# Self-attention, group norm, modulated deformable convolution and batch norm on eight images

A Trainium2 kernel in raw Bass, and a series of changes to it. Each change is traced through the code, then its result is given.

Each batch iteration runs 64 attention steps: the PE computes `scores`, the ACT writes their exponentials into one of four `P32` slots, the DVE and Pool take turns writing the low halves to `PL`, and the PE accumulates `pv` into two `O` banks of `R6`. Projection, group norm, offset prediction and 18 deformable sampling units follow, and batch norm closes the kernel. Small side products, called chunks, go through two alternating PSUM banks `G`; many of them already prepare queries, keys, values and row maxima for the next image. Every chunk has a place in a shared list, and `Section.at` turns its name into the counts that the engines await on `chunk_full`, `act_read` and `dve_read`. Further semaphores such as `p_exp`, `pv_done`, `o_norm` and `max_ready` order the remaining buffers.

## The inputs

The reference program's inputs, by name, type and shape:

~~~text
x: float32 [8, 384, 32, 32]
L0_conv_w_qkv: float32 [1152, 384]
L0_conv_w_proj: float32 [384, 384]
L0_conv_b_proj: float32 [384]
L1_conv_proj_w: float32 [384, 384, 3, 3]
L1_conv_proj_b: float32 [384]
L1_conv_off_w: float32 [18, 384, 3, 3]
L1_conv_off_b: float32 [18]
L1_conv_mask_w: float32 [9, 384, 3, 3]
L1_conv_mask_b: float32 [9]
L1_conv_gamma: float32 [384]
L1_conv_beta: float32 [384]
~~~

## The kernel

This version passes the check below. Parts that the changes do not touch are left out, as marked.

~~~python
import concourse.bass as bass
from concourse import mybir
from contextlib import ExitStack
import numpy as np
BATCH, CH, HW, PIX = 8, 384, 32, 1024
PART = 128
CT = CH // PART
HEADS, HD = 8, 48
PAIRS = HEADS // 2
HEAD_B = 64
PAIR_ROWS = HEAD_B + HD
QK_COLS = PAIR_ROWS + 1
GN_GROUPS = 32
GN_EPS, BN_EPS = 1e-5, 1e-5
TAPS, KX, KY = 9, 3, 3
MAX_OFF = HW // 4
NEAR_OFF = 3
OFF_CH = 3 * TAPS
LO_ROW, GRID_ROW = 32, 64
ONES_ROW = GRID_ROW + 2 * TAPS
CONV_TILES = PART // LO_ROW
HALF = 512
QT = PIX // PART
TILE_ROWS = HW // QT
VCOL = 2 * HD + 1
SCALE = HD ** -0.5
W_SCALE = 256.0
W_UN = 1.0 / W_SCALE
MAX_ROW, MAX_UNIT = HD, 16.0
P_BUFS, LAG = 4, 2
PAD = HW + 2
STEPS = HEADS * QT
UNITS = 2 * TAPS
BOX_R, BOX_C = 8, 16
BOX_Y, BOX_X = HW // BOX_R, HW // BOX_C
BOXES = BOX_Y * BOX_X
HALF_ROWS = HALF // HW
UNIT_COUNT = 8
HX_COLS = 400
CONVS = 3 * CT * CT
M_COLS = 1120
def unit(u):
    half, tap = divmod(u, TAPS)
    return (half,) + divmod(tap, KY)
def column_window(u, g, reach):
    kx = unit(u)[1]
    return max(0, BOX_C * g + 1 - kx - reach), min(HW, BOX_C * (g + 1) + 1 - kx + reach)
# ... lines 48 to 74 left out
def per_unit(reach):
    return 4 if reach == NEAR_OFF else 8
def ring(reach):
    return 4 if reach == NEAR_OFF else 2
def weight(reach):
    return UNIT_COUNT // per_unit(reach)
def ahead(u, c, reach):
    return divmod(u * per_unit(reach) + c + ring(reach), per_unit(reach))
GROUPS_AT, SHIFT_AT = 18, 20
STATS_AT = {4 + 2 * n: n for n in range(2 * CT)}
NORM_AT = {24: 0, 32: 1, 40: 2}
TRANSPOSE_AT = {38: ("oT", 0, 0), 39: ("oT", 0, 1), 54: ("oT", 1, 0), 55: ("oT", 1, 1), 61: ("oT", 2, 0)}
BIAS_AT = {12: (0,), 13: (1,), 14: (2,)}
Y_AT, Y_STATS_AT = TAPS + 1, TAPS + 2
READERS = {"v": "AD", "qk": "AD", "max": "D", "maxT": "A", "gn": "D", "oT": "AD", "proj": "D", "comb": "AD",
           "pos": "A", "mask": "D", "reach": "D", "hx": "A", "hy": "D"}
QK = [("qk", i, w, h) for i in range(PAIRS) for w in range(2) for h in range(2)]
MAXIMA = [("max", i, n) for i in range(PAIRS) for n in range(4 * QT)]
DRAIN = QK[0:3]
GN_FILL = QK[3:5]
POS_FILL = [("v", n) for n in range(6)]
HX_FILL = [("v", 6), ("v", 7)]
def slot_fills():
    samples, convs, maxima, made = [[] for _ in range(UNITS)], [[] for _ in range(UNITS)], list(MAXIMA), list(QK[5:])
    convs[0] = made[:3]
    made = made[3:]
    due = []
    for u in range(1, UNITS):
        samples[u], maxima = maxima[:4], maxima[4:]
        convs[u], due = due, []
        convs[u] += made[:2]
        made = made[2:]
        count = 2 if u < 5 else 4
        convs[u] += maxima[:count]
        maxima = maxima[count:]
        due = [("maxT", n[1]) for n in samples[u] + convs[u] if n[0] == "max" and n[2] == 4 * QT - 1]
    if maxima or made or due != [("maxT", PAIRS - 1)]:
        raise ValueError("all chunks must have a slot")
    return samples, convs
SAMPLE_FILL, CONV_FILL = slot_fills()
def beside(u, start):
    fills = CONV_FILL[u] if start else []
    if u + 2 >= UNITS:
        return fills
    return [("pos", u + 2)] + fills[:1] + [("mask", u + 2)] + fills[1:]
def spots(n):
    return ([2, 6] + [13 + 13 * k // max(1, n - 2) for k in range(n - 2)])[:n]
def step_chunks(s, start):
    out = [TRANSPOSE_AT[s]] if s in TRANSPOSE_AT else []
    return out + ([("gn", 0)] if start and s == GROUPS_AT else [])
def with_readers(names):
    return [(n, READERS[n[0]], 1) for n in names]
# ... lines 127 to 162 left out
START = start_chunks()
BEFORE_TAPS, LAST_BEFORE = batch_chunks(True), batch_chunks(False)
if (len(BEFORE_TAPS) + len(tap_chunks(NEAR_OFF, True))) % 2:
    BEFORE_TAPS = [(("pass", ""), "", 1)] + BEFORE_TAPS
PER_BATCH = BEFORE_TAPS + tap_chunks(NEAR_OFF, True)
def reads(chunks, who):
    return sum(w for _, r, w in chunks if (r != "" if who == "F" else who in r))
class Section:
    def __init__(self, chunks, before, batch=0):
        self.chunks, self.follows, self.start = chunks, bool(before), len(before)
        self.index = {n: g for g, (n, _, _) in enumerate(chunks)}
        self.base = {w: batch * reads(PER_BATCH, w) + reads(before, w) for w in "FAD"}
    def at(self, name, who):
        return self.base[who] + reads(self.chunks[:self.index[name] + 1], who)
    def bank(self, name):
        return (self.start + self.index[name]) % 2
# ... lines 179 to 183 left out
def start_section():
    return Section(START, [])
def before_taps(b, final=False):
    return Section(LAST_BEFORE if final else BEFORE_TAPS, START, b)
def tap_section(b, reach, final=False):
    return Section(tap_chunks(reach, not final), START + (LAST_BEFORE if final else BEFORE_TAPS), b)
# ... lines 190 to 193 left out
DVE_STEPS = [s for s in range(STEPS) if s % 2 == 0]
POOL_STEPS = [s for s in range(STEPS) if s not in DVE_STEPS]
START_LINKS, BATCH_LINKS = 3, 19
GN_LINKS = 3
PER_M = UNITS * UNIT_COUNT
PER_P = UNITS * CT
PER_HATS, PER_SPLIT_HATS = UNITS, UNITS - 1
BOTH = HEAD_B + OFF_CH
def build(nc, x, wqk, wv, wp, wd, wc, bias_p, bias_c, bias_d, gamma, beta, c16, grid, c32, out, x1_d, y_d):
    fp32, fp16, bf16 = mybir.dt.float32, mybir.dt.float16, mybir.dt.bfloat16
    ALU, ACT, AX = mybir.AluOpType, mybir.ActivationFunctionType, mybir.AxisListType
    ctx = ExitStack()
    with ctx:
        def sb(name, shape, dt):
            return ctx.enter_context(nc.sbuf_tensor(name, shape, dt))
        def sem(name):
            return ctx.enter_context(nc.semaphore(name))
        X1 = sb("X1", [128, CT, PIX], fp32)
        XA = sb("XA", [128, CT, 2, PIX], fp16)
        XB = sb("XB", [128, 2, CT, PIX], fp16)
        XP = sb("XP", [128, 2, CT, PAD, PAD], fp16)
        QK4 = sb("QK4", [128, 4, PAIRS, PIX], fp16)
        QH, QL, KH, KL = [QK4[:, n, :, :] for n in range(4)]
        VS = sb("VS", [128, QT, HEADS, VCOL + 1], fp16)
        P32 = sb("P32", [128, P_BUFS, PIX], fp32)
        PL = sb("PL", [128, P_BUFS, PIX], fp16)
        TAPW = CT * CH
        WALL = sb("WALL", [128, (2 * TAPS + 2) * TAPW], fp16)
        WQK = sb("WQK", [128, 2, CT, 2 * PAIRS, QK_COLS], fp16)
        WP = sb("WP", [128, 2, CT, CH], fp16)
        WC = sb("WC", [128, CT * TAPS, 2 * OFF_CH], fp16)
        SEL = sb("SEL", [128, 2 * TAPS + BOX_Y + BOX_X + 1, 128], fp16)
        C32 = sb("C32", [128, 128 + 128 + HEAD_B + 6], fp32)
        BIAS = sb("BIAS", [128, 4, CT], fp32)
        CBIAS = sb("CBIAS", [128, 2], fp32)
        MXP = sb("MXP", [128, 2, 2 * QT, 2], fp32)
        MX = sb("MX", [128, 2 * QT], fp32)
        MR = sb("MR", [2 * QT, 128], fp16)
        ORS = sb("ORS", [128, QT], fp32)
        ST6 = sb("ST6", [128, 6, 6], fp32)
        MV = sb("MV", [128, 2], fp32)
        GM = sb("GM", [128, 8], fp32)
        BST = sb("BST", [128, CT, 2 * BATCH, 6], fp32)
        BMV = sb("BMV", [128, CT, 2], fp32)
        BSC = sb("BSC", [128, 4, CT], fp32)
        POSS = sb("POSS", [128, PIX], fp16)
        RMX = sb("RMX", [128, 1], fp32)
        FAR = sb("FAR", [1, 2], mybir.dt.int32)
        FMX = sb("FMX", [1, 2], fp32)
        XR = XA[:, :, :, :].rearrange("p t a n -> p (t a n)").bitcast(fp32).rearrange("p (t n) -> p t n", t=CT)
        XN = P32[:, 0:CT, :]
        CV = P32[:, CT, :]
        TV = P32[:, CT, :]
        PHL = P32[:, 0:CT, :].bitcast(fp16).rearrange("p t n -> p (t n)") \
            .rearrange("p (b a t n) -> p b a t n", b=2, a=2, t=CT)
        PLF = PL[:, :, :].rearrange("p a n -> p (a n)")
        HX = PLF[:, 0:8 * HX_COLS].bitcast(fp32).rearrange("p (b g n) -> p b g n", b=2, g=BOX_X)
        H16 = PLF[:, 8 * HX_COLS:8 * HX_COLS + HALF]
        HL = sb("HL", [128, 2, HALF], fp16)
        XT = XB[:, :, :, :].rearrange("p a t n -> p (a t n)").rearrange("p (a j c) -> p a j c", a=2, j=BOXES)
        ON = XP[:, :, :, :, :].rearrange("p a t h w -> p (a t h w)")[:, 0:2 * CT * PIX].bitcast(fp32) \
            .rearrange("p (q c) -> p q c", q=QT)
        YS = XP[:, :, :, :, :].rearrange("p a t h w -> p (a t h w)")[:, 0:2 * CT * PIX].bitcast(fp32) \
# ... lines 257 to 259 left out
        CLIP, MSK = M32[0:BOTH, 0:HALF], M32[0:BOTH, HALF:2 * HALF]
        MHL = sb("MHL", [128, 2, M_COLS], fp16)
        WDH, WDL, WVO = 0, TAPS * TAPW, 2 * TAPS * TAPW
        SELP, SELM, SELY, SELX, ZERO = 0, TAPS, 2 * TAPS, 2 * TAPS + BOX_Y, 2 * TAPS + BOX_Y + BOX_X
        IDENT, GMAT, CMB, COL = C32[:, 0:128], C32[:, 128:256], C32[:, 256:256 + HEAD_B], 256 + HEAD_B
        IS_POS, IS_MASK, NEG_POS, IS_LO, MHALF, MAX_UNITS = [C32[:, COL + n:COL + n + 1] for n in range(6)]
        G = [ctx.enter_context(nc.psum_tensor(f"G{n}", [128, HALF], fp32)) for n in range(2)]
        R6 = ctx.enter_context(nc.psum_tensor("R6", [128, 6, HALF], fp32))
        ST = [R6[:, 2 * n:2 * n + 2, :].rearrange("p a n -> p (a n)") for n in range(2)]
        O = [R6[:, 4 + n, 0:QT * (HD + 1)].rearrange("p (q d) -> p q d", q=QT) for n in range(2)]
# ... lines 270 to 289 left out
        conv_read = sem("conv_read")
        x_split = sem("x_split")
        x_biased = sem("x_biased")
        xph_ready = sem("xph_ready")
        xpl_ready = sem("xpl_ready")
        max_ready = sem("max_ready")
        maxrow_in = sem("maxrow_in")
        scores_full = sem("scores_full")
        p_exp = sem("p_exp")
        p_low_dve = sem("p_low_dve")
        p_low_pool = sem("p_low_pool")
        pv_done = sem("pv_done")
        o_norm = sem("o_norm")
# ... lines 303 to 343 left out
        START_PIECES = CT + 1
# ... lines 345 to 355 left out
        NP = len(pieces)
        QKF = QK4[:, :, :, :].rearrange("p a i n -> p (a i n)")
# ... lines 358 to 360 left out
        XS = len(x_ring)
        FINAL = [BATCH - 1] + list(range(BATCH - 1))
        def YF(k):
            if k % 4 == 0:
                return YS[:, :, :].rearrange("p t n -> p (t n)")
            return WALL[:, (k % 4 - 1) * 2 * CT * PIX:k % 4 * 2 * CT * PIX].bitcast(fp32)
        def XF(k):
            return x_ring[k % XS]
        X1F, YSF = x_ring[0], YS[:, :, :].rearrange("p t n -> p (t n)")
        SELF = SEL[:, :, :].rearrange("p a n -> p (a n)")
        START_NAMES = [n for n, _, _ in START]
        def cols_of(h):
            return slice(h * HALF, (h + 1) * HALF)
        def high_view(s):
            return P32[:, s % P_BUFS, :].bitcast(bf16).rearrange("p (n two) -> p n two", two=2)[:, :, 1]
        def slot(u, c, reach):
            size = M_COLS // ring(reach)
            return (u * per_unit(reach) + c) % ring(reach) * size
        def in_boxes(a):
            return a.rearrange("p (g y x) -> p g y x", g=BOX_X, x=BOX_C)
        def inside(a):
            return a[:, 1:HW + 1, 1:HW + 1].rearrange("p y (g x) -> p g y x", g=BOX_X)
        def tap_sections(eng, b, final):
            near, far = [tap_section(b, reach, final) for reach in (NEAR_OFF, MAX_OFF)]
            near.base = far.base = {w: eng.snap(v) for w, v in near.base.items()}
            return {NEAR_OFF: near, MAX_OFF: far}
# ... lines 387 to 394 left out
            def load_x(b):
                sp.dma_start(X1F, x[bass.ds(b, 1), :, :].rearrange("a p n -> (a p) n")).then_inc(x_in, 16)
            def load_next(b):
                sp.dma_start(XR.rearrange("p t n -> p (t n)"),
                             x[bass.ds(b, 1), :, :].rearrange("a p n -> (a p) n")).then_inc(xa_in, 16)
# ... lines 400 to 422 left out
            def x1_done(b, final):
                sp.wait_ge(dve_read, before_taps(b, final).at(("proj", CT - 1, 1), "D"))
# ... lines 425 to 452 left out
        def _(pool):
            XPV = XP[:, :, :, :, :].rearrange("p a t h w -> p (a t) h w")
            def group_rstd(count):
                pool.wait_ge(gn_var, count)
                pool.tensor_tensor(GM[:, 4:5], GM[:, 3:4], MHALF, ALU.pow).then_inc(gn_rstd, 1)
            wqk_cols = WQK[:, :, :, :, :].rearrange("p a t m n -> p (a t m) n")
            pool.memset(wqk_cols[:, :, HD:HEAD_B], 0.0)
            pool.memset(wqk_cols[:, :, PAIR_ROWS:QK_COLS], 0.0)
            pool.memset(POSS[:, :], 0.0)
            pool.memset(CBIAS[:, :], 0.0)
            pool.memset(RMX[:, :], 0.0)
            pool.memset(VS[:, :, :, 2 * HD:2 * HD + 1], 1.0).then_inc(cleared, 1)
            pool.memset(FMX[:, :], 0.0).then_inc(y_out, 16)
            pool.wait_ge(consts_in, 16 * 9)
            group_rstd(1)
            def batch(b, final):
                for s in POOL_STEPS:
                    pool.wait_ge(p_exp, b * STEPS + s + 1)
                    pool.tensor_tensor(PL[:, s % P_BUFS, :], P32[:, s % P_BUFS, :], high_view(s),
                                       ALU.subtract).then_inc(p_low_pool, 1)
                    if not final and s == GROUPS_AT + 1:
                        group_rstd(b * 2 + 2)
                pool.wait_ge(chunk_full, before_taps(b, final).at(("oT", CT - 1, 1), "F"))
                zeros = SEL[:, ZERO, 0:PAD].unsqueeze(1).to_broadcast([128, 2 * CT, PAD])
                pool.tensor_tensor(XPV[:, :, 0, :], zeros, zeros, ALU.add)
                pool.memset(XPV[:, :, PAD - 1, :], 0.0)
                for e in (0, PAD - 1):
                    last = pool.memset(XPV[:, :, 1:HW + 1, e], 0.0)
                last.then_inc(border_zero, 1)
                group_rstd(b * 2 + (2 if final else 3))
                def hat_halves(u, split_0, read_count):
                    v, low = TV[:, cols_of(u % 2)], H16
                    pool.wait_ge(dve_read, read_count)
                    pool.tensor_tensor(low, v, IS_LO.to_broadcast([128, HALF]), ALU.mult).then_inc(hats_scaled, 1)
                    pool.wait_ge(hats_scaled, split_0 + u)
                    pool.tensor_tensor(HL[:, u % 2, :], v, low, ALU.subtract).then_inc(hl_ready, 1)
                pool.wait_ge(reach_known, b + 1)
                pool.tensor_tensor(FMX[:, 1:2], FMX[:, 0:1], FMX[:, 0:1], ALU.add)
                far = pool.value_load(FAR[0:1, 0:1])
                secs = tap_sections(pool, b, final)
                m_0 = pool.snap(b * PER_M)
                split_0 = pool.snap(b * PER_SPLIT_HATS)
                mask_1 = pool.snap(before_taps(b, final).at(("mask", 1), "D"))
                def taps(reach):
                    sec = secs[reach]
                    def split_m(u, c):
                        o, cols = slot(u, c, reach), made(u, reach)[c][4]
                        pool.wait_ge(m_high, m_0 + (u * per_unit(reach) + c + 1) * weight(reach))
                        pool.tensor_tensor(MHL[:, 1, o:o + cols], M32[:, o:o + cols], MHL[:, 0, o:o + cols],
                                           ALU.subtract).then_inc(m_low, weight(reach))
                    for c in range(ring(reach)):
                        split_m(0, c)
                    hat_halves(1, split_0, mask_1)
                    for u in range(UNITS):
                        for c in range(per_unit(reach)):
                            nu, nc = ahead(u, c, reach)
                            if nu < UNITS:
                                split_m(nu, nc)
                        if u + 2 < UNITS:
                            hat_halves(u + 2, split_0, sec.at(("mask", u + 2), "D"))
                by_reach(pool, far, taps)
# ... lines 514 to 527 left out
        def _(act):
            def chunk(sec, name):
                act.wait_ge(chunk_full, sec.at(name, "F"))
                return G[sec.bank(name)]
            def split_piece(n):
                act.wait_ge(stage_in[n % 3], 16 * (n // 3 + 1))
                for k, (hi, lo) in enumerate(pieces[n][2]):
                    last = act.activation(hi, staged(n, k), ACT.Copy, scale=W_SCALE)
                last.then_inc(w_high, 1)
# ... lines 537 to 543 left out
            def bias_residual(t):
                act.activation(X1[:, t, :], X1[:, t, :], ACT.Identity, bias=BIAS[:, 0, t:t + 1]).then_inc(x_biased, 1)
            def read_chunk(name, sec, b):
                if name[0] == "v":
                    act.activation(VS[:, name[1], :, HD:2 * HD],
                                   chunk(sec, name)[:, 0:CH].rearrange("p (h d) -> p h d", d=HD),
                                   ACT.Copy, scale=W_UN).then_inc(act_read, 1)
                if name[0] == "qk":
                    _, i, w, h = name
                    ps = chunk(sec, name)
                    if w == 0:
                        act.activation(QH[0:PAIR_ROWS, i, cols_of(h)], ps[0:PAIR_ROWS, :], ACT.Copy,
                                       scale=W_UN).then_inc(act_read, 1)
                    else:
                        act.activation(KH[0:QK_COLS, i, cols_of(h)], ps[0:QK_COLS, :], ACT.Identity,
                                       bias=MAX_UNITS[0:QK_COLS, :], scale=W_UN).then_inc(act_read, 1)
                if name[0] == "oT":
                    act.activation(XB[:, 0, name[1], cols_of(name[2])], chunk(sec, name)[:, :],
                                   ACT.Copy).then_inc(act_read, 1)
                if name[0] == "maxT":
                    ps = chunk(sec, name)
                    if not (isinstance(b, int) and b == 0 and name[1] == 0):
                        act.wait_ge(maxrow_in, b * 32 * PAIRS + 32 * name[1])
                    act.activation(MR[:, :], ps[0:2 * QT, 0:128], ACT.Copy,
                                   scale=-1.0 / MAX_UNIT).then_inc(act_read, 1)
            act.wait_ge(cleared, 1)
            for n in range(START_PIECES):
                split_piece(n)
            act.wait_ge(consts_in, 16 * 9)
            act.wait_ge(half_bias, 1)
            act.wait_ge(gn_shift, 1)
            for t in range(CT):
                next_halves(t, 0)
            act.wait_ge(x_in, 16)
            for t in range(CT):
                bias_residual(t)
            sec, n = start_section(), START_PIECES
            for name in START_NAMES:
                read_chunk(name, sec, 0)
                if name[0] in ("v", "qk") and n < NP:
                    split_piece(n)
                    n += 1
            def batch(b, final):
                sec = before_taps(b, final)
                for s in range(STEPS):
                    act.wait_ge(scores_full, b * STEPS + s + 1)
                    if s >= P_BUFS:
                        act.wait_ge(pv_done, b * STEPS + s - P_BUFS + 1)
                    act.activation(P32[:, s % P_BUFS, :], ST[s % 2], ACT.Exp, scale=SCALE).then_inc(p_exp, 1)
                    for name in step_chunks(s, not final):
                        read_chunk(name, sec, b)
# ... lines 595 to 606 left out
                for t in range(CT):
# ... lines 608 to 610 left out
                    act.wait_ge(xn_ready, b * 3 + t + 1)
                    act.activation(inside(XP[:, 0, t]), in_boxes(XN[:, t, :]), ACT.Copy).then_inc(xph_ready, 1)
                    if t == 0 and not final:
                        read_chunk(GN_FILL[1], sec, b + 1)
                for t in range(CT):
                    act.wait_ge(xt_full, b * CT + t + 1)
                    for k in range(2):
                        act.activation(XT[:, 0, 4 * k:4 * k + 4, t * 128:(t + 1) * 128],
                                       R6[:, t % 2 * 2 + k, :].rearrange("p (j c) -> p j c", j=4),
                                       ACT.Copy).then_inc(xt_high, 1)
                for h in range(2):
                    act.wait_ge(conv_full, b * 2 + h + 1)
                    act.activation(CV[:, cols_of(h)], R6[:, 4 + h, :], ACT.Copy).then_inc(conv_read, 1)
                if not final:
                    read_chunk(POS_FILL[0], sec, b + 1)
                act.wait_ge(dve_read, sec.at(("comb",), "D"))
                act.activation(MSK, chunk(sec, ("comb",))[0:BOTH, :], ACT.Tanh, bias=CBIAS[0:BOTH, 1:2],
                               scale=0.5).then_inc(act_read, 1)
                def hats(ps, u, read_count):
                    v = TV[:, cols_of(u % 2)]
                    act.activation(v, ps[:, :], ACT.Abs, bias=NEG_POS).then_inc(act_read, 1)
                    act.wait_ge(act_read, read_count)
                    act.activation(v, v, ACT.Relu, bias=1.0, scale=-1.0).then_inc(hat_ready, 1)
                for u in range(2):
# ... lines 635 to 652 left out
                def taps(reach):
# ... lines 654 to 675 left out
                    for u in range(UNITS):
# ... lines 677 to 685 left out
                        for t in range(CT):
                            act.activation(PHL[:, u % 2, 0, t, :], R6[:, t, :], ACT.Copy).then_inc(p_hi, 1)
                        for name in beside(u, not final):
                            if name[0] == "pos":
                                ps = chunk(sec, name)
                                if u == 0:
                                    act.wait_ge(first_hats, hats_0)
                                else:
                                    act.wait_ge(hl_ready, split_0 + u)
                                hats(ps, u + 2, sec.at(name, "A"))
                            else:
                                read_chunk(name, sec, b + 1)
                        if not final:
                            if u in BIAS_AT and BIAS_AT[u][0] == 0:
                                act.wait_ge(x_in, b * 16 + 32)
                            for t in BIAS_AT.get(u, ()):
                                bias_residual(t)
                by_reach(act, far, taps)
                sec = secs[NEAR_OFF]
# ... lines 705 to 723 left out
        def _(dve):
            chained = [0, 0]
            def chain_from(base):
                chained[:] = [base, 0]
            def link(ins):
                chained[1] += 1
                ins.then_inc(dve_chain, 1)
                dve.wait_ge(dve_chain, chained[0] + chained[1])
            def expect(name, count):
                if chained[1] != count:
                    raise ValueError(f"{name} is {chained[1]}")
            def chunk(sec, name):
                dve.wait_ge(chunk_full, sec.at(name, "F"))
                return G[sec.bank(name)]
            def split_piece(n):
                dve.wait_ge(w_high, n + 1)
                for k, (hi, lo) in enumerate(pieces[n][2]):
                    last = dve.scalar_tensor_tensor(lo, staged(n, k), W_SCALE, hi, ALU.mult, ALU.subtract)
                last.then_inc(w_low, 1)
            def half_stats(n, tile):
                t, h = divmod(n, 2)
                return dve.bn_stats(ST6[:, n, :], tile[:, t, cols_of(h)])
# ... lines 746 to 761 left out
            def next_lower(t, b):
                dve.wait_ge(xa_high, b * CT + t + 1)
                dve.tensor_tensor(XA[:, t, 1, :], XF32, XA[:, t, 0, :], ALU.subtract).then_inc(x_split, 1)
            def read_chunk(name, sec, b):
                if name[0] == "gn":
                    group_var(name, sec)
                if name[0] == "v":
                    ps = chunk(sec, name)
                    dve.wait_ge(act_read, sec.at(name, "A"))
                    dve.scalar_tensor_tensor(VS[:, name[1], :, 0:HD], ps[:, 0:CH].rearrange("p (h d) -> p h d", d=HD),
                                             W_UN, VS[:, name[1], :, HD:2 * HD],
                                             ALU.mult, ALU.subtract).then_inc(dve_read, 1)
                if name[0] == "qk":
                    _, i, w, h = name
                    ps = chunk(sec, name)
                    dve.wait_ge(act_read, sec.at(name, "A"))
                    dve.scalar_tensor_tensor((QL, KL)[w][0:PAIR_ROWS, i, cols_of(h)], ps[0:PAIR_ROWS, :], W_UN,
                                             (QH, KH)[w][0:PAIR_ROWS, i, cols_of(h)],
                                             ALU.mult, ALU.subtract).then_inc(dve_read, 1)
                if name[0] == "oT":
                    _, t, h = name
                    ps = chunk(sec, name)
                    dve.wait_ge(act_read, sec.at(name, "A"))
                    dve.tensor_tensor(XB[:, 1, t, cols_of(h)], ps[:, :], XB[:, 0, t, cols_of(h)],
                                      ALU.subtract).then_inc(dve_read, 1)
                if name[0] == "max":
                    n = name[2]
                    dve.reduce_max(MXP[:, name[1] % 2, n // 2, n % 2:n % 2 + 1], chunk(sec, name)[:, :], AX.X).then_inc(dve_read, 1)
                    if n == 4 * QT - 1:
                        dve.wait_ge(dve_read, sec.at(name, "D"))
                        dve.reduce_max(MX[:, :], MXP[:, name[1] % 2, :, :], AX.X).then_inc(max_ready, 1)
            dve.wait_ge(cleared, 1)
            for n in range(START_PIECES):
                split_piece(n)
            dve.wait_ge(consts_in, 16 * 9)
            dve.tensor_scalar_mul(CBIAS[:, 1:2], CBIAS[:, 0:1], 0.5).then_inc(half_bias, 1)
            chain_from(0)
# ... lines 799 to 810 left out
                    split_piece(n)
                    n += 1
            expect("START_LINKS", START_LINKS)
            def batch(b, final):
                chain_from(b * BATCH_LINKS + START_LINKS)
                sec = before_taps(b, final)
                for s in range(STEPS + 2):
                    if s < STEPS:
                        for name in step_chunks(s, not final):
                            read_chunk(name, sec, b)
                    elif s == STEPS and not final:
                        read_chunk(DRAIN[0], sec, b + 1)
                    if not final:
                        if s in STATS_AT:
                            if STATS_AT[s] == 0:
                                dve.wait_ge(xa_in, b * 16 + 32)
                            last = half_stats(STATS_AT[s], XR)
                            if STATS_AT[s] == 5:
# ... lines 829 to 831 left out
                        if s - 1 in NORM_AT:
                            next_lower(NORM_AT[s - 1], b + 1)
                    if s in DVE_STEPS:
                        dve.wait_ge(p_exp, b * STEPS + s + 1)
                        dve.tensor_tensor(PL[:, s % P_BUFS, :], P32[:, s % P_BUFS, :], high_view(s),
                                          ALU.subtract).then_inc(p_low_dve, 1)
                    if s >= 2 and (s - 2) % QT == QT - 1:
                        block = (s - 2) // QT
                        i, h = divmod(block, 2)
                        dve.wait_ge(pv_done, b * STEPS + s - 1)
                        if block == 0:
                            dve.wait_ge(y_out, b * 16 + 16)
                        link(dve.reciprocal(ORS[:, :], O[block % 2][:, :, HD]))
                        for hd in range(2):
                            head, rows = 2 * i + hd, slice(hd * 4, hd * 4 + 4)
                            last = dve.tensor_tensor(ON[:, 4 * h:4 * h + 4, head * HD:(head + 1) * HD],
                                                     O[block % 2][:, rows, 0:HD],
                                                     ORS[:, rows].unsqueeze(2).to_broadcast([128, 4, HD]), ALU.mult)
                        last.then_inc(o_norm, 1)
                if not final:
                    for name in DRAIN[1:]:
                        read_chunk(name, sec, b + 1)
                read_chunk(("oT", CT - 1, 1), sec, b)
                dve.wait_ge(x_biased, b * 3 + 3)
                for n in range(6):
                    t, h = divmod(n, 2)
                    dve.scalar_tensor_tensor(X1[:, t, cols_of(h)], chunk(sec, ("proj", t, h))[:, :], W_UN,
                                             X1[:, t, cols_of(h)], ALU.mult, ALU.add).then_inc(dve_read, 1)
                    dve.wait_ge(dve_read, sec.at(("proj", t, h), "D"))
                    last = half_stats(n, X1)
                partition_stats(last)
# ... lines 863 to 880 left out
                dve.tensor_scalar(CLIP, chunk(sec, ("comb",))[0:BOTH, :], CBIAS[0:BOTH, 0:1], -float(MAX_OFF),
                                  ALU.add, ALU.max).then_inc(dve_read, 1)
                dve.wait_ge(dve_read, sec.at(("comb",), "D"))
                link(dve.tensor_scalar(CLIP, CLIP, float(MAX_OFF), IS_POS[0:BOTH, :], ALU.min, ALU.mult))
                if not final:
                    read_chunk(POS_FILL[1], sec, b + 1)
                dve.wait_ge(act_read, sec.at(("comb",), "A"))
                link(dve.scalar_tensor_tensor(CLIP, MSK, IS_MASK[0:BOTH, :], CLIP, ALU.mult, ALU.add))
                def position_halves(h):
                    half, cols = CLIP[h * HEAD_B:h * HEAD_B + OFF_CH, :], cols_of(h)
                    link(dve.tensor_copy(POSS[0:OFF_CH, cols], half))
                    dve.tensor_tensor(POSS[LO_ROW:LO_ROW + OFF_CH, cols], half, POSS[0:OFF_CH, cols],
                                      ALU.subtract).then_inc(pos_ready, 1)
                def mask_hats(ps, u, hat_count):
                    v = TV[:, cols_of(u % 2)]
                    dve.wait_ge(hat_ready, hat_count)
                    dve.tensor_tensor(v, ps[:, :], v, ALU.mult).then_inc(dve_read, 1)
                position_halves(0)
                if not final:
                    read_chunk(POS_FILL[2], sec, b + 1)
                dve.tensor_reduce(RMX[0:BOTH, :], CLIP, AX.X, ALU.max,
                                  apply_absolute_value=True).then_inc(rows_max, 1)
                position_halves(1)
                name = ("mask", 0)
                mask_hats(chunk(sec, name), 0, b * PER_HATS + 1)
                dve.wait_ge(dve_read, sec.at(name, "D"))
                link(dve.tensor_tensor(H16, TV[:, cols_of(0)], IS_LO.to_broadcast([128, HALF]), ALU.mult))
                dve.tensor_tensor(HL[:, 0, :], TV[:, cols_of(0)], H16, ALU.subtract).then_inc(first_hats, 1)
                if not final:
                    read_chunk(POS_FILL[3], sec, b + 1)
                dve.reduce_max(FMX[:, 0:1], chunk(sec, ("reach",))[0:1, 0:128], AX.X).then_inc(dve_read, 1)
                dve.wait_ge(dve_read, sec.at(("reach",), "D"))
                dve.tensor_scalar(FAR[:, 0:1], FMX[:, 0:1], NEAR_OFF - 2.0 ** -6, 0.0,
                                  ALU.is_gt, ALU.add).then_inc(reach_known, 1)
                if not final:
                    for name in POS_FILL[4:6]:
# ... lines 917 to 1001 left out
        def _(pe):
            def bank(sec, name):
                for w, count in sec.replaced(name):
                    pe.wait_ge(count_of[w], count)
                return G[sec.bank(name)]
# ... lines 1007 to 1010 left out
            def group_mean(name, sec, count):
                pe.wait_ge(gn_stats, count)
                pe.matmul(bank(sec, name)[:, 0:2], GMAT, MV[:, :], start=True, stop=True).then_inc(chunk_full, 1)
            def fill_chunk(name, sec, b):
                if name in (("v", 0), ("qk", 0, 0, 0)):
                    pe.wait_ge(x_split, b * 3 + 3)
                if name[0] == "gn":
                    group_mean(name, sec, 1)
                if name[0] == "v":
                    n = name[1]
                    v_w = [WALL[:, WVO + a * TAPW:WVO + (a + 1) * TAPW].rearrange("p (t c) -> p t c", t=CT)
                           for a in range(2)]
                    products(bank(sec, name)[:, 0:CH],
                             [(XA[:, t, xp_, n * 128:(n + 1) * 128], v_w[wp_][:, t, :])
                              for t in range(CT) for xp_, wp_ in ((0, 0), (0, 1), (1, 0))]).then_inc(chunk_full, 1)
                if name[0] == "qk":
                    _, i, w, h = name
                    products(bank(sec, name)[0:QK_COLS, :],
                             [(WQK[:, wp_, t, 2 * i + w, :], XA[:, t, xp_, cols_of(h)])
                              for t in range(CT) for wp_, xp_ in ((0, 0), (0, 1), (1, 0))]).then_inc(chunk_full, 1)
                if name[0] == "max":
                    _, i, n = name
                    hd, q, h = n // (2 * QT), n // 2 % QT, n % 2
                    r = hd * HEAD_B
                    if n == 0:
                        made = sec.at(("qk", i, 1, 1), "A") if ("qk", i, 1, 1) in sec.index else sec.base["A"]
                        pe.wait_ge(act_read, made)
                    pe.matmul(bank(sec, name)[:, :], QH[r:r + HD, i, q * 128:(q + 1) * 128],
                              KH[r:r + HD, i, cols_of(h)], start=True, stop=True).then_inc(chunk_full, 1)
                if name[0] == "oT":
                    _, t, h = name
                    last_head = ((t + 1) * 128 - 1) // HD
                    pe.wait_ge(o_norm, b * 2 * PAIRS + last_head // 2 * 2 + h + 1)
                    out = bank(sec, name)
                    for q in range(4):
                        last = pe.transpose(out[:, q * 128:(q + 1) * 128], ON[:, 4 * h + q, t * 128:(t + 1) * 128],
                                            IDENT)
                    last.then_inc(chunk_full, 1)
                if name[0] == "maxT":
                    pe.wait_ge(max_ready, b * PAIRS + name[1] + 1)
                    pe.transpose(bank(sec, name)[0:2 * QT, 0:128], MX[:, :], IDENT).then_inc(chunk_full, 1)
            pe.wait_ge(cleared, 1)
            pe.wait_ge(w_low, START_PIECES)
            pe.wait_ge(consts_in, 16 * 9)
            sec = start_section()
            for name in START_NAMES:
                fill_chunk(name, sec, 0)
            for n in (4, 5):
                pe.matmul(R6[:, n, :], SEL[:, ZERO, :], SELF[:, 0:HALF], start=True, stop=True)
            pe.wait_ge(w_low, NP)
            def batch(b, final):
                sec = before_taps(b, final)
                def scores(s):
                    i, s16 = divmod(s, 2 * QT)
                    h, kt = divmod(s16, QT)
                    if s16 == 0:
                        pe.wait_ge(maxrow_in, b * 32 * PAIRS + 32 * (i + 1))
                    if s >= 2:
                        pe.wait_ge(p_exp, b * STEPS + s - 1)
                    for n, (k, q, rows) in enumerate(((KH, QH, HD + 1), (KL, QH, HD), (KH, QL, HD))):
                        for hd in range(2):
                            r = hd * HEAD_B
                            last = pe.matmul(ST[s % 2][:, cols_of(hd)],
                                             k[r:r + rows, i, kt * 128:(kt + 1) * 128],
                                             q[r:r + rows, i, cols_of(h)], start=(n == 0), stop=(n == 2))
                    last.then_inc(scores_full, 1)
                def pv(s):
                    block, kt = divmod(s, QT)
                    if s in POOL_STEPS:
                        pe.wait_ge(p_low_pool, b * len(POOL_STEPS) + POOL_STEPS.index(s) + 1)
                    else:
                        pe.wait_ge(p_low_dve, b * len(DVE_STEPS) + DVE_STEPS.index(s) + 1)
                    if kt == 0 and block > 1:
                        pe.wait_ge(o_norm, b * 2 * PAIRS + block - 1)
                    for n in range(QT):
                        hd, q = divmod(n, 4)
# ... lines 1087 to 1092 left out
                        last = pe.matmul(out, PL[:, s % P_BUFS, pixels], VS[:, kt, head, HD:VCOL],
                                         start=False, stop=(kt == QT - 1), skip_group_check=True)
                    last.then_inc(pv_done, 1)
                for s in range(STEPS + LAG):
                    if s < STEPS:
                        scores(s)
                        for name in step_chunks(s, not final):
                            if name[0] == "gn":
                                group_mean(name, sec, b * 2 + 2)
                            else:
                                fill_chunk(name, sec, b)
                    elif not final:
                        fill_chunk(DRAIN[s - STEPS], sec, b + 1)
                    if s >= LAG:
                        pv(s - LAG)
                if not final:
                    fill_chunk(DRAIN[LAG], sec, b + 1)
                fill_chunk(("oT", CT - 1, 1), sec, b)
                pe.wait_ge(dve_read, sec.at(("oT", CT - 1, 1), "D"))
                for t in range(CT):
                    for h in range(2):
                        products(bank(sec, ("proj", t, h))[:, :],
                                 [(WP[:, wp_, k, t * 128:(t + 1) * 128], XB[:, xp_, k, cols_of(h)])
                                  for k in range(CT) for wp_, xp_ in ((0, 0), (0, 1), (1, 0))]).then_inc(chunk_full, 1)
                if not final:
                    fill_chunk(GN_FILL[0], sec, b + 1)
# ... lines 1119 to 1162 left out
                def hat_masks(sec, u):
                    pe.matmul(bank(sec, ("mask", u))[:, :], SEL[:, SELM + u % TAPS, :], POSS[:, cols_of(unit(u)[0])],
                              start=True, stop=True).then_inc(chunk_full, 1)
# ... lines 1166 to 1187 left out
                    def window(u, rows, x0, x1):
                        return HL[:, u % 2, :].rearrange("p (r c) -> p r c", c=HW)[:, rows, x0:x1]
# ... lines 1190 to 1326 left out
def kernel(x, L0_conv_w_qkv, L0_conv_w_proj, L0_conv_b_proj, L1_conv_proj_w, L1_conv_proj_b, L1_conv_off_w,
# ... lines 1328 to 1350 left out
        "beta": per_channel(L1_conv_beta),
        "c16": c16,
        "grid": grid,
        "c32": c32,
    }
    arrays = {k: np.ascontiguousarray(v) for k, v in arrays.items()}
    nc = bacc.Bacc("TRN2", target_bir_lowering=False, num_devices=1)
    args = [nc.dram_tensor(k, v.shape, mybir.dt.from_np(v.dtype), kind="ExternalInput").ap() for k, v in arrays.items()]
    shape = [BATCH, PART, CT * PIX]
    out = nc.dram_tensor("out", shape, mybir.dt.float32, kind="ExternalOutput").ap()
    x1_d = nc.dram_tensor("x1_scratch", shape, mybir.dt.float32, kind="Internal").ap()
    y_d = nc.dram_tensor("y_scratch", shape, mybir.dt.float32, kind="Internal").ap()
    build(nc, *args, out, x1_d, y_d)
# ... lines 1364 to 1366 left out
~~~

## The check

Each version is built for the chip and then run in the instruction-level simulator with its race detector on. The run must end, and the outputs must be finite and agree with the reference within bounds. A version can fail by a data race (a PSUM bank conflict among them), a semaphore race, a deadlock, NaN or inf, wrong values, a read of memory that it has not written, or a refusal by the build. The simulator fills memory that was never written with NaN and refuses most reads of bytes that still belong to an earlier tile.

## Change 1, to the kernel above

~~~diff
--- before.py
+++ after.py
@@ -226,7 +226,7 @@
         C32 = sb("C32", [128, 128 + 128 + HEAD_B + 6], fp32)
         BIAS = sb("BIAS", [128, 4, CT], fp32)
         CBIAS = sb("CBIAS", [128, 2], fp32)
-        MXP = sb("MXP", [128, 2, 2 * QT, 2], fp32)
+        MXP = sb("MXP", [128, 2 * QT, 2], fp32)
         MX = sb("MX", [128, 2 * QT], fp32)
         MR = sb("MR", [2 * QT, 128], fp16)
         ORS = sb("ORS", [128, QT], fp32)
@@ -786,10 +786,10 @@
                                       ALU.subtract).then_inc(dve_read, 1)
                 if name[0] == "max":
                     n = name[2]
-                    dve.reduce_max(MXP[:, name[1] % 2, n // 2, n % 2:n % 2 + 1], chunk(sec, name)[:, :], AX.X).then_inc(dve_read, 1)
+                    dve.reduce_max(MXP[:, n // 2, n % 2:n % 2 + 1], chunk(sec, name)[:, :], AX.X).then_inc(dve_read, 1)
                     if n == 4 * QT - 1:
                         dve.wait_ge(dve_read, sec.at(name, "D"))
-                        dve.reduce_max(MX[:, :], MXP[:, name[1] % 2, :, :], AX.X).then_inc(max_ready, 1)
+                        dve.reduce_max(MX[:, :], MXP[:, :, :], AX.X).then_inc(max_ready, 1)
             dve.wait_ge(cleared, 1)
             for n in range(START_PIECES):
                 split_piece(n)
~~~

The change drops the pair-parity dimension of `MXP`, so the row maxima of every head pair are written to and reduced from one buffer. Two things are to be checked: whether the `reduce_max` into `MX` has finished reading `MXP` before the next pair's first `max` chunk writes it, and whether all partial maxima of a pair are in `MXP` before that reduction reads them.

`dve.reduce_max(MX[:, :], MXP[:, :, :], AX.X).then_inc(max_ready, 1)` follows the chunk with n = 31. The next pair's first `max` chunk writes `MXP[:, 0, 0:1]` of the same buffer, and its branch waits only on `chunk_full`. In `fill_chunk` only `maxT` waits for `max_ready`. `slot_fills` puts `("max", 0, 31)` last in `convs[5]` and `("max", 1, 0)` first in `samples[6]`, while `("maxT", 0)` opens `convs[6]`. The matmul behind pair 1's `chunk_full` therefore does not depend on the reduction. The DVE's own last wait, on `dve_read`, covers the 32 chunk maxima but not the `MXP` read after them. The write follows that read with no semaphore between, which is a data race.

Each of the 32 writes adds 1 to `dve_read`, and `dve.wait_ge(dve_read, sec.at(name, "D"))` stands directly before the reduction, so its inputs are complete. On a chip the strict FIFO, and the 512 values the later instruction streams before its one write, should keep the two apart; the check still demands a semaphore.

Verdict: it fails with a data race.

Result: the version failed with a data race.

~~~text
RaceCondition: Single-core race (core 0)
WRITE(MXP) without proper synchronization with prior op READ(MXP) which is DVE instruction #434, but this WRITE is only synchronized with DVE instructions through #433.
Prior Instruction I-8208 : DVE TensorReduce wait:S[dve_read]>=R[DVE_tmp_8205] out=[dt.float32@MX_set:[[16, 128], [1, 16]]] in=[dt.float32@MXP_set:[[32, 128], [2, 16], [1, 2]]] op=AluOpType.max axis=AxisListType.X  update:S[max_ready]++1
Current Instruction I-8212 : DVE TensorReduce wait:S[chunk_full]>=R[DVE_tmp_8209] out=[dt.float32@MXP_set:[[32, 128], [1, 1]]] in=[dt.float32@G1_set:[[512, 128], [1, 512]]] op=AluOpType.max axis=AxisListType.X  update:S[dve_read]++1
~~~

## Change 2, to the kernel above

~~~diff
--- before.py
+++ after.py
@@ -27,7 +27,7 @@
 W_SCALE = 256.0
 W_UN = 1.0 / W_SCALE
 MAX_ROW, MAX_UNIT = HD, 16.0
-P_BUFS, LAG = 4, 2
+P_BUFS, LAG = 4, 3
 PAD = HW + 2
 STEPS = HEADS * QT
 UNITS = 2 * TAPS
@@ -90,14 +90,14 @@
            "pos": "A", "mask": "D", "reach": "D", "hx": "A", "hy": "D"}
 QK = [("qk", i, w, h) for i in range(PAIRS) for w in range(2) for h in range(2)]
 MAXIMA = [("max", i, n) for i in range(PAIRS) for n in range(4 * QT)]
-DRAIN = QK[0:3]
-GN_FILL = QK[3:5]
+DRAIN = QK[0:LAG + 1]
+GN_FILL = QK[LAG + 1:LAG + 3]
 POS_FILL = [("v", n) for n in range(6)]
 HX_FILL = [("v", 6), ("v", 7)]
 def slot_fills():
-    samples, convs, maxima, made = [[] for _ in range(UNITS)], [[] for _ in range(UNITS)], list(MAXIMA), list(QK[5:])
-    convs[0] = made[:3]
-    made = made[3:]
+    samples, convs, maxima, made = [[] for _ in range(UNITS)], [[] for _ in range(UNITS)], list(MAXIMA), list(QK[LAG + 3:])
+    convs[0] = made[:2]
+    made = made[2:]
     due = []
     for u in range(1, UNITS):
         samples[u], maxima = maxima[:4], maxima[4:]
@@ -814,12 +814,12 @@
             def batch(b, final):
                 chain_from(b * BATCH_LINKS + START_LINKS)
                 sec = before_taps(b, final)
-                for s in range(STEPS + 2):
+                for s in range(STEPS + LAG):
                     if s < STEPS:
                         for name in step_chunks(s, not final):
                             read_chunk(name, sec, b)
-                    elif s == STEPS and not final:
-                        read_chunk(DRAIN[0], sec, b + 1)
+                    elif not final:
+                        read_chunk(DRAIN[s - STEPS], sec, b + 1)
                     if not final:
                         if s in STATS_AT:
                             if STATS_AT[s] == 0:
@@ -835,10 +835,10 @@
                         dve.wait_ge(p_exp, b * STEPS + s + 1)
                         dve.tensor_tensor(PL[:, s % P_BUFS, :], P32[:, s % P_BUFS, :], high_view(s),
                                           ALU.subtract).then_inc(p_low_dve, 1)
-                    if s >= 2 and (s - 2) % QT == QT - 1:
-                        block = (s - 2) // QT
+                    if s >= LAG and (s - LAG) % QT == QT - 1:
+                        block = (s - LAG) // QT
                         i, h = divmod(block, 2)
-                        dve.wait_ge(pv_done, b * STEPS + s - 1)
+                        dve.wait_ge(pv_done, b * STEPS + s - LAG + 1)
                         if block == 0:
                             dve.wait_ge(y_out, b * 16 + 16)
                         link(dve.reciprocal(ORS[:, :], O[block % 2][:, :, HD]))
@@ -849,7 +849,7 @@
                                                      ORS[:, rows].unsqueeze(2).to_broadcast([128, 4, HD]), ALU.mult)
                         last.then_inc(o_norm, 1)
                 if not final:
-                    for name in DRAIN[1:]:
+                    for name in DRAIN[LAG:]:
                         read_chunk(name, sec, b + 1)
                 read_chunk(("oT", CT - 1, 1), sec, b)
                 dve.wait_ge(x_biased, b * 3 + 3)
~~~

The change raises `LAG` to 3 and derives `DRAIN`, `GN_FILL`, `slot_fills` and the vector engine's step loop from it. Two things are to be checked: whether the `P_BUFS` slots of `P32` and `PL` are reused only after their `pv`, with no cycle among `p_exp`, `pv_done` and `o_norm`, and whether all engines take the `DRAIN` and `GN_FILL` chunks in one order.

From s = 4 on, the ACT writes `P32[:, s % P_BUFS, :]` after `act.wait_ge(pv_done, b * STEPS + s - P_BUFS + 1)`, so `pv(s - 4)` is done; the same slot of `PL` is written only after that step's `p_exp`. The PE issues `pv(s - 4)` in iteration s - 1, and of the exponentials `scores(s)` awaits only those up to s - 2. The DVE normalises block k at step 8k + 10, after `pv(8k + 7)` of the same PE iteration. `pv(8k)`, in iteration 8k + 3, needs `o_norm` of block k - 2, made at step 8k - 6. The `oT` chunks at 38, 39, 54, 55 and 61 need blocks 2 to 6, made at 26, 34, 42, 50 and 58. No dependence points forward.

`DRAIN` is `QK[0:4]`. PE and DVE both take entries 0 to 2 at steps 64 to 66, then entry 3, then `("oT", 2, 1)`, whose block 7 is normalised at step 66. The ACT's step loop ends at `STEPS`, so no exponential waits behind `DRAIN`. `GN_FILL` is `QK[4:6]` and `convs[0]` holds `QK[6:8]`; units 1 to 4 take the last eight, two each.

Verdict: it passes the check.

Result: the version passed the check.

## Change 3, to the kernel above

~~~diff
--- before.py
+++ after.py
@@ -1097,10 +1097,7 @@
                     if s < STEPS:
                         scores(s)
                         for name in step_chunks(s, not final):
-                            if name[0] == "gn":
-                                group_mean(name, sec, b * 2 + 2)
-                            else:
-                                fill_chunk(name, sec, b)
+                            fill_chunk(name, sec, b + (name[0] == "gn"))
                     elif not final:
                         fill_chunk(DRAIN[s - STEPS], sec, b + 1)
                     if s >= LAG:
~~~

The change replaces the step loop's separate `group_mean` call with one `fill_chunk` call, whose batch argument is `b + (name[0] == "gn")`. Two things are to be checked: whether `oT` chunks still wait for the `o_norm` count of batch `b`, and whether the `gn` matmul reads `MV` only after `gn_stats` has counted that batch's statistics.

`step_chunks` yields only `oT` and `gn` names. For `oT` the argument is `b + False`, so `fill_chunk` still waits for `b * 2 * PAIRS + last_head // 2 * 2 + h + 1`. At step 38, `("oT", 0, 0)` has `last_head` 2 and awaits 8b + 3, which is blocks 0 to 2 of batch b, normalised by DVE step 25. The count for batch b is unchanged.

For `gn` the branch calls `group_mean(name, sec, 1)`, so the wait on `gn_stats` falls from `b * 2 + 2` to 1, a count the first image's statistics already gave. It no longer orders this read of `MV`. `STATS_AT` ends at step 14 with n = 5, and the DVE takes `if STATS_AT[s] == 5:` before that step's subtraction, which raises `p_low_dve`. The PE fills `gn` at step 18, after iteration 16 issued `pv(14)`, which waited for `p_low_dve` to reach 32b + 8. The Trainium skill's "PSUM — Partial Sum Buffer" calls VectorE's queue strict FIFO and says that attached increments fire on completion. The statistics therefore precede that increment, and the matmul reads the right `MV`.

Verdict: it passes the check.

Result: the version passed the check.
